# A change to a kernel

A Trainium2 kernel in raw Bass. Each change is traced through the code before it is run; then its result is given, and at the end why.

## The inputs

From the reference program:

~~~python
kernel_name = 'mk_seq_preln_d2_jaxref_r4_2d83eb'
~~~

The reference program's inputs, by name, type and shape:

~~~text
L0_attn_x: float32 [2, 1024, 512]
L0_attn_Wq: float32 [16, 512, 32]
L0_attn_bq: float32 [16, 32]
L0_attn_Wk: float32 [16, 512, 32]
L0_attn_bk: float32 [16, 32]
L0_attn_Wv: float32 [16, 512, 32]
L0_attn_bv: float32 [16, 32]
L0_attn_Wo: float32 [512, 512]
L0_attn_bo: float32 [512]
L0_ffn_gate_w: float32 [32, 512]
L0_ffn_w_gate_proj: float32 [32, 192, 512]
L0_ffn_w_up_proj: float32 [32, 192, 512]
L0_ffn_w_down_proj: float32 [32, 512, 192]
L1_attn_w_in: float32 [2048, 512]
L1_attn_w_param: float32 [2064, 512]
L1_attn_w_out: float32 [512, 1024]
L1_ffn_lut: float32 [16]
L1_ffn_gate_idx: int32 [1376, 512]
L1_ffn_up_idx: int32 [1376, 512]
L1_ffn_down_idx: int32 [512, 1376]
~~~

## The kernel

This version passes the check below. Parts that the changes do not touch are left out, as marked.

~~~python
import math
import concourse.bass as bass
from concourse import mybir
from contextlib import ExitStack
F32 = mybir.dt.float32
I32 = mybir.dt.int32
ALU = mybir.AluOpType
ACT = mybir.ActivationFunctionType
AX = mybir.AxisListType
P = 128
N_TOK = 2048
D = 512
KD = D // P
TILES = N_TOK // P
GROUP = 512
# ... lines 16 to 23 left out
HEADS = 16
DH = D // HEADS
BATCH = 2
T = N_TOK // BATCH
# ... lines 28 to 37 left out
    def sem(name):
        taken.append(nc.alloc_semaphore(name))
        return taken[-1]
# ... lines 41 to 46 left out
    x_loaded = [nc.alloc_semaphore(f"x_loaded{q}") for q in range(QUARTERS)]
# ... lines 48 to 60 left out
def layernorm_transposed(nc, name, x_res, x_hi, x_lo, ident, weights, rows_out=None, addends=None):
# ... lines 62 to 65 left out
    with ExitStack() as ctx:
        sb = lambda n, s: ctx.enter_context(nc.sbuf_tensor(f"{name}_{n}", s, F32))
# ... lines 68 to 72 left out
        ps = [ctx.enter_context(nc.psum_tensor(f"{name}_tps{b}", [P, KD, P], F32)) for b in range(2)]
        sem = semaphores(ctx, nc)
        stats_done, aggregated, var_done, std_done, rstd_done, xn_ready, transposed, hi_done, lo_done, w_hi_done, w_lo_done = [
            sem(f"{name}_{n}") for n in ("stats_done", "aggregated", "var_done", "std_done", "rstd_done", "xn_ready", "transposed", "hi_done", "lo_done",
                                         "w_hi_done", "w_lo_done")]
# ... lines 78 to 85 left out
        def staged(n):
            hi = weights[n][1]
# ... lines 88 to 112 left out
        def _(dve):
# ... lines 114 to 126 left out
            def low_part(i):
                dve.wait_ge(hi_done, i + 1)
                toks = slice(i * P, (i + 1) * P)
# ... lines 130 to 150 left out
        def _(act):
            def deviations(q):
                act.wait_ge(var_done, q + 1)
                nc.scalar.activation(std[:, quarter(q)], var_eps[:, quarter(q)], ACT.Sqrt).then_inc(std_done, 1)
            def normalize(i):
                act.wait_ge(shift_ready, i // QT + 1)
                if i >= XB:
                    act.wait_ge(transposed, i - XB + 1)
                    if rows_out is not None:
                        act.wait_ge(rows_stored[i % XB], 16 * (i // XB))
                nc.scalar.activation(xn[:, i % XB, :], x_res[:, i, :], ACT.Identity, bias=shift[:, i:i + 1], scale=rstd[:, i:i + 1]).then_inc(xn_ready, 1)
# ... lines 162 to 177 left out
        def _(pe):
            with pe.Fori(0, TILES // XB) as turn:
                for b in range(XB):
                    i = turn * XB + b
                    pe.wait_ge(xn_ready, i + 1)
                    pe.wait_ge(lo_done, i + 1)
                    for k in range(KD):
                        last = nc.tensor.transpose(ps[b % 2][:, k, :], xn[:, b, k * P:(k + 1) * P], ident[:, :])
                    last.then_inc(transposed, 1)
def attention(nc, x_in, x_res, x_loaded, ident, w, b_qk, b_v, wo, bo, w_raw, w_split):
    qk = {n: nc.dram_tensor(f"{n}_parts", (HEADS, 2, DH, N_TOK), F32).ap() for n in "qk"}
    with ExitStack() as ctx:
        inv_sums = nc.dram_tensor("inv_sums", (HEADS, N_TOK), F32).ap()
# ... lines 191 to 202 stand in the diff
    BUFS = 3
    XB = 2
    SUB = GROUP // P
    PAIR = 2
    PAIRS_OF_TILES = TILES // PAIR
    STAGES = 4
# ... lines 209 to 225 stand in the diff
        sem = semaphores(ctx, nc)
        stats_done, aggregated, var_done, std_done, rstd_done, xn_ready, transposed, x_hi_done, x_lo_done, w_hi_done, w_lo_done = [
            sem("a_ln_" + n) for n in ("stats_done", "aggregated", "var_done", "std_done", "rstd_done", "xn_ready", "transposed", "hi_done", "lo_done",
                                       "w_hi_done", "w_lo_done")]
        w_loaded = [sem(f"a_w_loaded{b}") for b in range(STAGES)]
# ... lines 231 to 239 stand in the diff
            h0 = m % (MT // 2) * HT
            return qk["qk"[m // (MT // 2)]][h0:h0 + HT, part, :, g * GROUP:(g + 1) * GROUP]
        @block.sync
        def _(sp):
# ... lines 244 to 249 left out
            def load_x(q):
                load_quarter(sp, x_in, x_res, q, x_loaded[q])
            load_w(0)
            load_x(1)
            sp.dma_start(bias[:, :], b_qk).then_inc(bias_loaded, 16)
            sp.dma_start(bias_v[:, :], b_v.partition_broadcast(P)).then_inc(bias_loaded, 16)
            load_x(2)
            load_w(1)
            load_x(3)
            load_w(2)
            sp.dma_start(bias_o[:, :], bo.partition_broadcast(P)).then_inc(bias_o_loaded, 16)
# ... lines 261 to 282 stand in the diff
                pe.wait_ge(xn_ready, i + 1)
                if i >= 2:
                    pe.wait_ge(x_lo_done, i - 1)
                for k in range(KD):
                    last = nc.tensor.transpose(ps_x[i % 2][:, k, :], xn[:, i % XB, k * P:(k + 1) * P], ident[:, :])
                last.then_inc(transposed, 1)
            def project(n):
                g, m = STEPS[n]
                if n >= PS:
                    pe.wait_ge(lo_done, n - PS + 1)
                if m == 0:
                    pe.wait_ge(x_lo_done, (g + 1) * SUB)
                if n == 0:
                    pe.wait_ge(w_lo_done, KD)
                if n == MT // 2:
# ... lines 298 to 304 stand in the diff
                    pe.wait_ge(w_lo_done, 2 * KD)
                if t >= 2:
                    pe.wait_ge(v_added, t - 1)
                terms = [(k, x, a) for k in range(KD) for x, a in ((x_hi, w_hi), (x_lo, w_hi), (x_hi, w_lo))]
                for i, (k, x, a) in enumerate(terms):
                    last = nc.tensor.matmul(ps_v[t % 2][:, :], x[:, k, toks(t)], a[:, k, 2 * D:3 * D], start=(i == 0), stop=(i == 3 * KD - 1))
                last.then_inc(v_product, 1)
            for i in range(SUB):
                turn(i)
            for u, (kind, n) in enumerate(UNITS):
                if kind == "qk":
# ... lines 316 to 326 stand in the diff
                act.wait_ge(var_done, p + 1)
                nc.scalar.activation(std[:, pair(p)], var_eps[:, pair(p)], ACT.Sqrt).then_inc(std_done, 1)
# ... lines 329 to 331 left out
            def high_x(i):
                act.wait_ge(transposed, i + 1)
                nc.scalar.copy(x_hi[:, :, toks(i)], ps_x[i % 2][:, :, :]).then_inc(x_hi_done, 1)
            def high_qk(n):
                m = STEPS[n][1]
                act.wait_ge(product, n + 1)
                if n >= BUFS:
                    act.wait_ge(hi_stored[n % BUFS], n // BUFS * 16)
                    act.wait_ge(lo_done, n - BUFS + 1)
                nc.scalar.activation(hi[:, n % BUFS, :], ps[n % PS][:, :], ACT.Identity, bias=bias[:, m:m + 1]).then_inc(hi_done, 1)
            for p in range(2):
                deviations(p)
            for i in range(SUB):
                high_w(i)
                high_x(i)
                if i == 1:
                    deviations(2)
            for n in range(KD, 2 * KD):
                high_w(n)
            act.wait_ge(bias_loaded, 32)
# ... lines 352 to 364 stand in the diff
                if p % PAIR == 0:
                    dve.wait_ge(x_loaded[p // PAIR], 16)
                for i in range(p * PAIR, (p + 1) * PAIR):
                    nc.vector.bn_stats(stats[:, i, :], x_res[:, i, :]).then_inc(stats_done, 1)
                dve.wait_ge(stats_done, (p + 1) * PAIR)
                for i in range(p * PAIR, (p + 1) * PAIR):
                    nc.vector.bn_aggr(mv[:, i, :], stats[:, i, :]).then_inc(aggregated, 1)
                dve.wait_ge(aggregated, (p + 1) * PAIR)
                nc.vector.tensor_scalar_add(var_eps[:, pair(p)], mv[:, pair(p), 1], LN_EPS).then_inc(var_done, 1)
            def normalize(i):
                p = i // PAIR
                if i % PAIR == 0:
                    dve.wait_ge(std_done, p + 1)
                    nc.vector.reciprocal(rstd[:, pair(p)], std[:, pair(p)]).then_inc(rstd_done, 1)
                    dve.wait_ge(rstd_done, p + 1)
                if i >= XB:
                    dve.wait_ge(transposed, i - XB + 1)
                nc.vector.tensor_scalar(xn[:, i % XB, :], x_res[:, i, :], mv[:, i, 0:1], rstd[:, i:i + 1], ALU.subtract, ALU.mult).then_inc(xn_ready, 1)
            def low_x(i):
                dve.wait_ge(x_hi_done, i + 1)
                nc.vector.tensor_tensor(x_lo[:, :, toks(i)], ps_x[i % 2][:, :, :], x_hi[:, :, toks(i)].bitcast(F32), ALU.subtract).then_inc(x_lo_done, 1)
            def low_qk(n):
                m = STEPS[n][1]
                dve.wait_ge(hi_done, n + 1)
                if n >= BUFS:
                    dve.wait_ge(lo_stored[n % BUFS], n // BUFS * 16)
                nc.vector.scalar_tensor_tensor(lo[:, n % BUFS, :], ps[n % PS][:, :], bias[:, m:m + 1],
                                               hi[:, n % BUFS, :].bitcast(F32), ALU.add, ALU.subtract).then_inc(lo_done, 1)
            def add_v(t):
                dve.wait_ge(v_product, t + 1)
                nc.vector.tensor_tensor(v_rows[:, t, :], ps_v[t % 2][:, :], bias_v[:, :], ALU.add).then_inc(v_added, 1)
            for p in range(2):
                pair_moments(p)
            for i in range(SUB + 1):
                normalize(i)
                if i > 0:
                    low_x(i - 1)
                if i == 1:
# ... lines 403 to 425 stand in the diff
    HALF = T // 2
    HB = TB // 2
    CHUNKS = [(s, max(s * P, t0), t0 + HALF - max(s * P, t0)) for t0 in range(0, T, HALF) for s in range((t0 + HALF) // P)]
    LOWER = [(a, tb, 0, (tb + 1) * P) for a in range(BATCH) for tb in reversed(range(HB))]
    UPPER = [(a, tb, c, min(HALF, (tb + 1) * P - c)) for c in range(0, T, HALF) for a in range(BATCH) for tb in reversed(range(HB, TB))]
    ROWS = LOWER + UPPER
    NCH = len(CHUNKS)
    N_LOW = len(LOWER)
    N_Q_UP = N_LOW + BATCH * HB
    PER_UNIT = BATCH * NCH
    RING = 4
    BUFS = 3
    VW = DH + 1
    COL = 64
# ... lines 440 to 447 stand in the diff
        v_pair = [sb(f"v_pair{b}", [P, TILES, VW]) for b in range(E)]
        probs = [[sb(f"probs{a}{b}", [P, HALF]) for b in range(RING)] for a in range(BATCH)]
        y_st, raw_wo = sb("y_st", [P, T]), sb("raw_wo", [P, KD, D])
        neg_max, second = sb("neg_max", [P, BATCH, TB]), sb("second_max", [P, BATCH, HB])
        max_cols = sb("max_cols", [P, HB, P], F32R)
        ident, ident_r = sb("att_ident", [P, P]), sb("ident_r", [P, P], F32R)
        ident_bf, mask, mask_T = sb("ident_bf", [P, P], BF16), sb("causal_mask", [P, P], BF16), sb("causal_mask_T", [P, P], BF16)
        warm = sb("exp_warm", [P, 1])
        raw_gu, raw_dn = [sb(f"e_raw_gu{x}", [P, GU]) for x in range(2)], [sb(f"e_raw_dn{x}", [P, DN]) for x in range(2)]
        gu_parts, dn_parts = [sb(f"e_gu_parts{x}", [P, 2 * GU], F32R) for x in range(2)], sb("e_dn_parts", [P, 3 * D], F32R)
        pb = lambda n, w: ctx.enter_context(nc.psum_tensor(n, [P, w], F32))
        ps_r, ps_c = [pb(f"ps_r{b}", HALF) for b in range(BUFS)], [pb(f"ps_c{b}", HALF) for b in range(BUFS)]
        ps_t, ps_y = pb("ps_turned", HALF), pb("ps_y", HALF)
        sem = semaphores(ctx, nc)
        low_loaded, q_up_loaded, k_up_loaded = [[sem(f"{n}_loaded{b}") for b in range(E)] for n in ("qk_low", "q_up", "k_up")]
        consts, rows_done, max_done, joined, parts_done, turned, shift_ready, cols_done, exp_done, v_ready, pv_done, y_done, y_stored, turns_begun, loads_begun, warmed = [
            sem(n) for n in ("att_consts", "rows_done", "max_done", "max_joined", "max_parts_done", "max_turned", "shift_ready", "cols_done", "exp_done", "v_ready",
                             "pv_done", "y_done", "y_stored", "v_turns_begun", "q_loads_begun", "exp_warmed")]
        gu_loaded, dn_loaded = [sem(f"e_gu_loaded{x}") for x in range(2)], [sem(f"e_dn_loaded{x}") for x in range(2)]
        gu_stored, dn_stored = [sem(f"e_gu_stored{x}") for x in range(2)], sem("e_dn_stored")
        gu_split, dn_split = sem("e_gu_split"), sem("e_dn_split")
        wo_loaded, wo_split = sem("wo_loaded"), sem("wo_split")
        block = ctx.enter_context(nc.Block())
        unit = lambda it, e: it * E + e
        after = lambda it, e: (it, e + 1) if e + 1 < E else (it + 1, 0)
        before = lambda it, e: (it, e - 1) if e > 0 else (it - 1, E - 1)
        @block.gpsimd
        def _(pool):
# ... lines 476 to 479 left out
            pool.memset(raw_gu[0][:, :T], 0.0).then_inc(consts, 1)
            pool.memset(raw_gu[1][:, :T], 1.0).then_inc(consts, 1)
            pool.wait_ge(consts, 6 + E)
            pool.affine_select(out=y_st[:, :], in_=y_st[:, :], compare_op=ALU.is_ge, fill=0.0,
                               base=K_QK + 1, pattern=[[0, T]], channel_multiplier=-1).then_inc(consts, 1)
            pool.affine_select(out=raw_gu[1][:, :T], in_=raw_gu[1][:, :T], compare_op=ALU.is_ge, fill=0.0,
                               base=-K_QK - 2, pattern=[[0, T]], channel_multiplier=1).then_inc(consts, 1)
            pool.affine_select(out=mask[:, :], in_=mask[:, :], compare_op=ALU.is_ge, fill=NEG,
                               base=0, pattern=[[-1, P]], channel_multiplier=1).then_inc(consts, 1)
            pool.affine_select(out=mask_T[:, :], in_=mask_T[:, :], compare_op=ALU.is_ge, fill=NEG,
                               base=0, pattern=[[1, P]], channel_multiplier=-1).then_inc(consts, 1)
# ... lines 491 to 515 stand in the diff
                pool.sem_inc(turns_begun, 1)
# ... lines 517 to 532 stand in the diff
                nc.gpsimd.tensor_copy(hi, raw_dn[x][:, :D]).then_inc(dn_split, 1)
                pool.wait_ge(dn_split, p * 4 + 2)
                pool.sem_inc(turns_begun, 1)
                nc.gpsimd.tensor_tensor(lo, raw_dn[x][:, :D], hi.bitcast(F32), ALU.subtract).then_inc(dn_split, 1)
                pool.wait_ge(dn_split, p * 4 + 3)
                pool.sem_inc(turns_begun, 1)
# ... lines 539 to 560 stand in the diff
            pool.wait_ge(wo_split, 1)
# ... lines 562 to 569 stand in the diff
            def load_q(it, e, half, loaded):
                for row, i, j in ((0, 0, 2), (2, 0, 1)):
                    sp.dma_start(q_st[e][row * DH:(row + j - i) * DH, :, half * HALF:(half + 1) * HALF].bitcast(F32), part("q", unit(it, e), i, j, half)).then_inc(loaded, 16)
            def load_k(it, e, half, loaded):
                for row, i, j in ((0, 0, 1), (1, 0, 2)):
                    sp.dma_start(k_st[e][row * DH:(row + j - i) * DH, :, half * HALF:(half + 1) * HALF].bitcast(F32), part("k", unit(it, e), i, j, half)).then_inc(loaded, 16)
            def after_column(it, e, j):
                sp.wait_ge(cols_done, unit(it, e) * PER_UNIT + (j + 1) * BATCH)
                sp.sem_inc(loads_begun, 1)
            def store(it, e):
                u = unit(it, e)
                sp.wait_ge(y_done, u * 2 + 3)
                sp.sem_inc(loads_begun, 1)
                for a in range(BATCH):
                    toks = slice(a * T, (a + 1) * T)
                    sp.dma_start(yT[bass.ds(u, 1), :, toks].rearrange("h d t -> (h d) t"), y_st[a * COL:a * COL + DH, :]).then_inc(y_stored, 16)
                    sp.dma_start(all_sums[bass.ds(u, 1), toks], y_st[a * COL + DH:a * COL + DH + 1, :]).then_inc(y_stored, 16)
            def body(it, final):
# ... lines 588 to 609 left out
        def _(pe):
            pe.sem_inc(pv_done, BATCH * RING)
            def rows(it, e, n):
                a, tb, c, w = ROWS[n]
                ps = ps_r[n % BUFS]
# ... lines 615 to 641 left out
            def columns(it, e, j, a):
                u = unit(it, e)
                s, t0, width = CHUNKS[j]
                ps = ps_c[(j * BATCH + a) % BUFS]
# ... lines 646 to 667 left out
            def body(it, first, final):
# ... lines 669 to 786 left out
def output_projection(nc, x_res, yT, all_sums, inv_sums, wo_hi, wo_lo):
    SUB = GROUP // P
    STEPS = [(g, k) for g in range(GROUPS) for k in range(KD)]
    with ExitStack() as ctx:
        sb = lambda n, s, dt=F32: ctx.enter_context(nc.sbuf_tensor(n, s, dt))
# ... lines 792 to 797 left out
        sem = semaphores(ctx, nc)
        loaded = [[sem(f"o_loaded{b}{k}") for k in range(KD)] for b in range(2)]
        sums_loaded, inverted, inv_stored, y_ready = sem("sums_loaded"), sem("sums_inverted"), sem("inv_stored"), sem("o_y_ready")
        hi_done, lo_done, product, added = (
            sem("o_hi_done"), sem("o_lo_done"), sem("o_product"), sem("o_added"))
        block = ctx.enter_context(nc.Block())
        toks = lambda g: slice(g * GROUP, (g + 1) * GROUP)
# ... lines 805 to 847 left out
        def _(dve):
# ... lines 849 to 856 left out
            def add(g):
# ... lines 858 to 863 left out
            for n, (g, k) in enumerate(STEPS):
# ... lines 865 to 867 left out
                if k == KD - 1:
                    low_part(n)
                    if g > 0:
                        add(g - 1)
            add(GROUPS - 1)
EXPERTS = 32
TOP_K = 8
INTER_E = 192
# ... lines 876 to 881 stand in the diff
PAD = 2
GU_ROW, DN_ROW = 2 * INTER_E + PAD, D + PAD
GU_ROWS, DN_ROWS = 2 * KD, 3
SLOT = GU_ROWS * GU_ROW + DN_ROWS * DN_ROW
SLOTS = P
BLOCKS = 160
PER_EXPERT = N_TOK // SLOTS
ROW_W = D + EXPERTS
RING = 6
# ... lines 891 to 896 left out
U, X_TURNS = 16, 16
# ... lines 898 to 907 left out
def load_expert(nc, sp, j, block_meta, w_split, ring, gate_up_loaded, down_loaded, free=None):
    NB = BLOCK_COLS * P
    EXPERT_AT, RING_AT, NEW_AT = 0, NB, 2 * NB
    W_UP, DN_AT = 2 * INTER_E, GU_ROWS * GU_ROW
    expert = sp.value_load(block_meta[0:1, bass.ds(j + EXPERT_AT, 1)], min_val=0, max_val=EXPERTS - 1)
    place = sp.value_load(block_meta[0:1, bass.ds(j + RING_AT, 1)], min_val=0, max_val=(RING - 1) * SLOT)
    new = sp.value_load(block_meta[0:1, bass.ds(j + NEW_AT, 1)], min_val=0, max_val=1)
    gate_up = ring[:, bass.ds(place, DN_AT)].rearrange("p (r c) -> p r c", c=GU_ROW)[:, :, :W_UP]
    down = ring[:, DN_AT:][:, bass.ds(place, SLOT - DN_AT)].rearrange("p (r c) -> p r c", c=DN_ROW)[:, :, :D]
# ... lines 917 to 921 left out
        sp.dma_start(dst.bitcast(F32), src, cond=new, bounds_check="skip_entire_dma").then_inc(loaded, 16)
def mixture_of_experts(nc, x_res, ident, gate_wT, w_split, lut, idx, w_ffn):
# ... lines 924 to 927 left out
    with ExitStack() as ctx:
        sb = lambda n, s, dt=F32: ctx.enter_context(nc.sbuf_tensor(n, s, dt))
# ... lines 930 to 933 left out
        gu_loaded, dn_loaded = [[nc.alloc_semaphore(f"m_{n}_loaded{b}") for b in range(U)] for n in ("gate_up", "down")]
        with ExitStack() as first:
            sb_f = lambda n, s: first.enter_context(nc.sbuf_tensor(n, s, F32R))
            x_hi, x_lo = sb_f("m_x_hi", [P, KD, N_TOK]), sb_f("m_x_lo", [P, KD, N_TOK])
# ... lines 938 to 945 left out
def route(nc, x_res, x_hi, x_lo, gw_hi, gw_lo, weight, chosen, ident, zeros, acc, x_rows, acc_ready, pads_ready):
    TAKEN = -3.0e38
    with ExitStack() as ctx:
        sb = lambda n, s: ctx.enter_context(nc.sbuf_tensor(n, s, F32))
        logits, shifted = sb("logits", [P, TILES, EXPERTS]), sb("shifted", [P, TILES, EXPERTS])
        rest = sb("rest", [P, TILES, EXPERTS])
# ... lines 952 to 954 left out
        ps = ctx.enter_context(nc.psum_tensor("ps_logits", [P, TILES, EXPERTS], F32))
        sem = nc.alloc_semaphore
        product, copied, turned, step = sem("logits_done"), sem("logits_copied"), sem("logits_turned"), sem("route_step")
# ... lines 958 to 1002 left out
def dispatch(nc, weight, chosen, x_rows, meta, block_meta, token_of, pads_ready, shared, ring, w_split, gu_loaded, dn_loaded):
    E, C, RT, B = EXPERTS, BLOCK_COLS, 8, 4
    assert N_TOK <= 2048 and max(BLOCKS, SLOTS) <= 2048
    with ExitStack() as ctx:
        sb = lambda n, s, dt=F32: ctx.enter_context(nc.sbuf_tensor("d_" + n, s, dt))
        chosen_bf, before, ones = sb("chosen_bf", [P, TILES, E], BF16), sb("before", [P, P], BF16), sb("ones", [P, P], BF16)
        token_i, block_i, fill_i, turn_i = sb("token_i", [P, TILES], I32), sb("block_i", [P, C], I32), sb("fill_i", [P, PER_EXPERT], I32), sb("turn_i", [P, RT], I32)
        token, block_no, fill, turn_at, one = sb("token", [P, TILES]), sb("block_no", [P, C]), sb("fill", [P, PER_EXPERT]), sb("turn_at", [P, RT]), sb("one", [P, E])
        places_i, places, pad_i, pad_row = sb("places_i", [P, BLOCKS], I32), sb("places", [P, BLOCKS], F16), sb("pad_i", [P, 1], I32), sb("pad_row", [P, 1])
# ... lines 1012 to 1025 left out
        sem = lambda n: new_sem("d_" + n)
# ... lines 1027 to 1179 left out
def experts(nc, x_res, ident, x_rows, acc, block_meta, token_of, w_split, acc_ready, lut, idx, w_ffn, xg_all, ring, gu_loaded, dn_loaded):
    TURNS = 8
    BODIES = BLOCKS // U
    NB = BLOCK_COLS * P
    EXPERT_AT, RING_AT = 0, NB
    GU_HI, GU_LO, DN_AT = 0, KD * GU_ROW, GU_ROWS * GU_ROW
    DN_HI, DN_LO, DN_REST = [DN_AT + n * DN_ROW for n in range(DN_ROWS)]
    W_UP = 2 * INTER_E
    STEPS = 19
    assert BLOCKS % U == 0 and BODIES == EARLY_LOOKUPS and LUT == 16
    with ExitStack() as ctx:
        sb = lambda n, s, dt=F32: ctx.enter_context(nc.sbuf_tensor("m_" + n, s, dt))
        xg = [xg_all[:, b * ROW_W:(b + 1) * ROW_W] for b in range(X_TURNS)]
        x_hi, x_lo = [sb(f"xT_hi{b}", [P, KD, P], F32R) for b in range(2)], [sb(f"xT_lo{b}", [P, KD, P], F32R) for b in range(2)]
# ... lines 1194 to 1202 left out
        sem = lambda n: nc.alloc_semaphore("m_" + n)
        x_loaded, scattered = [sem(f"x_loaded{b}") for b in range(X_TURNS)], [sem(f"scattered{b}") for b in range(TURNS)]
# ... lines 1205 to 1210 left out
        exists = lambda j: not isinstance(j, int) or 0 <= j < BLOCKS
        later = lambda j: not isinstance(j, int) or j > 0
        at = lambda it, b, d, n=TURNS: (it * U + b + d, (b + d) % n, it * (U // n) + (b + d) // n)
# ... lines 1214 to 1247 left out
        def _(pe):
# ... lines 1249 to 1256 left out
            def ring_place(j):
                return pe.value_load(block_meta[0:1, bass.ds(j + RING_AT, 1)], min_val=0, max_val=(RING - 1) * SLOT)
            def up(it, j, b, w, place):
                pe.wait_ge(gu_loaded[w], it * 16 + 16)
                pe.wait_ge(x_lo_done, j + 1)
                if later(j - 1):
                    pe.wait_ge(h_done, j - 1)
                terms = [(x_hi, GU_HI), (x_lo, GU_HI), (x_hi, GU_LO)]
                for n, (k, (x, first)) in enumerate([(k, t) for k in range(KD) for t in terms]):
                    last = nc.tensor.matmul(ps_u[b % 2][:, :W_UP], x[b % 2][:, k, :], ring[:, first + k * GU_ROW:][:, bass.ds(place, W_UP)],
                                            start=(n == 0), stop=(n == 3 * KD - 1))
                last.then_inc(up_done, 1)
            def turn_h(m, b):
                pe.wait_ge(h_done, m + 1)
                if later(m - 1):
                    pe.wait_ge(h_lo_done, m - 1)
# ... lines 1273 to 1280 stand in the diff
                    pe.wait_ge(y_done, m - 1)
                terms = [(h_hi, 0, DN_HI), (h_lo, 0, DN_HI), (h_hi, 0, DN_LO), (h_hi, 1, DN_REST), (h_lo, 1, DN_REST)]
# ... lines 1283 to 1308 stand in the diff
                act.wait_ge(x_turned, m + 1)
                if later(m - 1):
                    act.wait_ge(up_done, m - 1)
                nc.scalar.copy(x_hi[b % 2][:, :, :], ps_x[b % 2][:, :, :]).then_inc(x_hi_done, 1)
# ... lines 1313 to 1327 left out
            def step(it, b):
                nxt, down_of, turn_of, own = [at(it, b, d) for d in (1, -2, -1, 0)]
# ... lines 1330 to 1360 left out
        def _(dve):
# ... lines 1362 to 1378 left out
            def step(it, b):
                nxt, turn_of, own = [at(it, b, d, X_TURNS if d == 0 else TURNS) for d in (1, -1, 0)]
                if exists(nxt[0]):
                    split_x(*nxt[:2])
                if exists(turn_of[0]):
                    split_h(*turn_of[:2])
                if exists(own[0]):
                    weigh(*own[:2])
                    look_up(it, b)
# ... lines 1388 to 1444 left out
CHUNKS = N_TOK // CHUNK_TOK
SEQ_TOK = N_TOK // 2 // S_HEADS
STEPS = SEQ_TOK // CHUNK_TOK
SEQS = 4
S_TOK = SEQS * SEQ_TOK
# ... lines 1450 to 1452 left out
HALF_TOK = S_TOK // HALVES
rows_of = lambda half: slice(half * STATE, (half + 1) * STATE)
def state_space(nc, x_res, ident, expert_sums, w_proj, w_dt, w_out, lut, idx, w_ffn):
    proj = nc.dram_tensor("proj", (M_TILES, P, N_TOK), F32).ap()
# ... lines 1457 to 1459 left out
        sb = lambda n, s: ctx.enter_context(nc.sbuf_tensor(n, s, F32))
# ... lines 1461 to 1473 left out
    toks = slice(half * HALF_TOK, (half + 1) * HALF_TOK)
# ... lines 1475 to 1477 left out
    toks = bass.ds(g * S_TOK + half * HALF_TOK, HALF_TOK)
# ... lines 1479 to 1484 left out
    SUB = GROUP // P
    XB = 4
    PAIR = 2
    PAIRS_OF_TILES = TILES // PAIR
# ... lines 1489 to 1493 left out
        sb = lambda n, s, dt=F32: ctx.enter_context(nc.sbuf_tensor(n, s, dt))
        x_hi, x_lo = sb("s_x_hi", [P, KD, N_TOK], F32R), sb("s_x_lo", [P, KD, N_TOK], F32R)
# ... lines 1496 to 1507 left out
        ps = [ctx.enter_context(nc.psum_tensor(f"s_ps{g}", [P, GROUP], F32)) for g in range(GROUPS)]
# ... lines 1509 to 1512 left out
        sem = semaphores(ctx, nc)
# ... lines 1514 to 1520 left out
        hi_done, lo_done, product, out_done = sem("s_hi_done"), sem("s_lo_done"), sem("s_product"), sem("s_out_done")
# ... lines 1522 to 1524 left out
        z_loaded, step, act_step, turned, cs_stored, numbered = [
            sem(n) for n in ("z_loaded", "decay_step", "decay_act_step", "decay_turned", "cs_stored", "positions_numbered")]
        block = ctx.enter_context(nc.Block())
        pair = lambda p: slice(p * PAIR, (p + 1) * PAIR)
        toks = lambda i: slice(i * P, (i + 1) * P)
# ... lines 1530 to 1626 left out
            def turn(i):
                pe.wait_ge(xn_ready, i + 1)
                if i >= 2:
                    pe.wait_ge(x_lo_done, i - 1)
                for k in range(KD):
                    last = nc.tensor.transpose(ps_x[i % 2][:, k, :], xn[:, i % XB, k * P:(k + 1) * P], ident[:, :])
                last.then_inc(transposed, 1)
# ... lines 1634 to 1681 left out
            def deviations(p):
                act.wait_ge(var_done, p + 1)
                nc.scalar.activation(std[:, pair(p)], var_eps[:, pair(p)], ACT.Sqrt).then_inc(std_done, 1)
# ... lines 1685 to 1690 left out
            def normalize(i):
                act.wait_ge(shift_ready, i // PAIR + 1)
                if i >= XB:
                    act.wait_ge(transposed, i - XB + 1)
                nc.scalar.activation(xn[:, i % XB, :], x_res[:, i, :], ACT.Identity, bias=shift[:, i:i + 1], scale=rstd[:, i:i + 1]).then_inc(xn_ready, 1)
# ... lines 1696 to 1835 left out
    BODIES = S_GROUPS // 2
    with ExitStack() as ctx:
        sb = lambda n, s: ctx.enter_context(nc.sbuf_tensor(n, s, F32))
# ... lines 1839 to 1854 left out
        sem = nc.alloc_semaphore
# ... lines 1856 to 2130 left out
    SUB = GROUP // P
    BODIES = (JT - 1) // 2
# ... lines 2133 to 2137 left out
    gate, up = [flat[n * size:(n + 1) * size].rearrange("(k p i) -> p k i", p=P, i=INTER) for n in range(2)]
    down = flat[2 * size:3 * size].rearrange("(i d) -> i d", d=D)
    with ExitStack() as ctx:
        sb = lambda n, s, dt=F32: ctx.enter_context(nc.sbuf_tensor(n, s, dt))
        x_hi, x_lo = sb("f_x_hi", [P, KD, N_TOK], F32R), sb("f_x_lo", [P, KD, N_TOK], F32R)
# ... lines 2143 to 2152 left out
        sem = nc.alloc_semaphore
        loaded = [sem(f"f_loaded{b}") for b in range(2)]
        stored = sem("out_stored")
        w_hi_done, w_lo_done, up_done, silu_done, h_done, hi_done, lo_done, down_done, added = [
            sem("f_" + n) for n in ("w_hi_done", "w_lo_done", "up_done", "silu_done", "h_done", "hi_done", "lo_done", "down_done", "added")]
# ... lines 2158 to 2197 left out
            def turn(i):
                pe.wait_ge(xn_ready, i + 1)
                if i >= SUB:
                    pe.wait_ge(x_lo_done, i - SUB + 1)
                for k in range(KD):
                    last = nc.tensor.transpose(turned[i % SUB][:, k, :], xn[:, i % SUB, k * P:(k + 1) * P], ident[:, :])
                last.then_inc(transposed, 1)
# ... lines 2205 to 2244 left out
            def body(it, final, begun=1):
                runs = runs_of(final)
                for r in range(runs):
                    if r + 1 < begun:
                        pass
                    elif r + 1 < runs:
                        up_product(it, r + 1)
                    elif not final:
                        up_product(it + 1, 0)
                    down_product(it, r)
# ... lines 2255 to 2283 left out
            def body(it, final):
                for r in range(runs_of(final)):
                    silu_of(it, r)
                    high_h(it, r)
                    if r % GROUPS < PARTS and not final:
                        split_next(split_hi, it, r)
            def deviations(q):
                act.wait_ge(var_done, q + 1)
                nc.scalar.activation(std[:, group_of(q)], var_eps[:, group_of(q)], ACT.Sqrt).then_inc(std_done, 1)
            def high_x(i):
                act.wait_ge(transposed, i + 1)
                nc.scalar.copy(x_hi[:, :, toks_of(i)], turned[i % SUB][:, :, :]).then_inc(x_hi_done, 1)
# ... lines 2296 to 2344 left out
            def body(it, final):
                runs = runs_of(final)
                for r in range(runs):
                    if r > 0:
                        add_run(it, r - 1)
                    hidden(it, r)
                    low_h(it, r)
                    if r % GROUPS < PARTS and not final:
                        split_next(split_lo, it, r)
                add_run(it, runs - 1)
# ... lines 2355 to 2366 left out
            def normalize(i):
                if i >= SUB:
                    dve.wait_ge(transposed, i - SUB + 1)
                nc.vector.tensor_scalar(xn[:, i % SUB, :], x_res[:, i, :], mv[:, i, 0:1], rstd[:, i:i + 1], ALU.subtract, ALU.mult).then_inc(xn_ready, 1)
            def low_x(i):
                dve.wait_ge(x_hi_done, i + 1)
                nc.vector.tensor_tensor(x_lo[:, :, toks_of(i)], turned[i % SUB][:, :, :], x_hi[:, :, toks_of(i)].bitcast(F32), ALU.subtract).then_inc(x_lo_done, 1)
# ... lines 2374 to 2407 left out
        x_res = ctx.enter_context(nc.sbuf_tensor("x_res", [P, TILES, D], F32))
        ident = ctx.enter_context(nc.sbuf_tensor("ident", [P, P], F32))
        w_ffn = nc.dram_tensor("w_ffn", (LOOKUPS, P, LOOKUP), F32).ap()
        x_loaded = load_tokens(nc, t["x"], x_res, ident)
        w_split = nc.dram_tensor("w_split", (EXPERTS, P, W_EXPERT), F32).ap()
# ... lines 2413 to 2460 left out
~~~

## The check

Each version is built for the chip and then run in the instruction-level simulator with its race detector on. The run must end, and the outputs must be finite and agree with the reference within bounds. A version can fail by a data race, a semaphore race, a deadlock, NaN or inf, wrong values, a read of memory that it has not written, or a refusal by the build. The simulator fills memory that was never written with NaN and refuses most reads of bytes that still belong to an earlier tile.

## Change 1, to the kernel above

~~~diff
--- before.py
+++ after.py
@@ -191,12 +191,12 @@
         v_rows = ctx.enter_context(nc.sbuf_tensor("v_rows", [P, TILES, D], F32))
         yT = nc.dram_tensor("yT", (HEADS, DH, N_TOK), F32).ap()
         all_sums = nc.dram_tensor("prob_sums", (HEADS, N_TOK), F32).ap()
-        norm_and_project(nc, x_in, x_res, x_loaded, ident, w, b_qk, b_v, bo, qk, v_rows)
+        norm_and_project(nc, x_in, x_res, x_loaded, ident, w, b_qk, b_v, bo, qk, v_rows, w_raw, w_split)
         wo_hi = ctx.enter_context(nc.sbuf_tensor("wo_hi", [P, KD, D], F32R))
         wo_lo = ctx.enter_context(nc.sbuf_tensor("wo_lo", [P, KD, D], F32R))
         attend(nc, qk, v_rows, yT, all_sums, w_raw, w_split, wo, wo_hi, wo_lo)
         output_projection(nc, x_res, yT, all_sums, inv_sums, wo_hi, wo_lo)
-def norm_and_project(nc, x_in, x_res, x_loaded, ident, w, b_qk, b_v, bo, qk, v_rows):
+def norm_and_project(nc, x_in, x_res, x_loaded, ident, w, b_qk, b_v, bo, qk, v_rows, w_raw, w_split):
     MT = 2 * D // P
     HT = P // DH
     PS = 4
@@ -209,17 +209,25 @@
     STEPS = [(g, m) for g in range(GROUPS) for m in range(MT)]
     V_EVERY = len(STEPS) // TILES
     PIECES = [(c, k) for c in (0, 2, 1) for k in range(KD)]
-    UNITS = [unit for n in range(MT) for unit in ([("qk", n)] if n % V_EVERY < V_EVERY - 1 else [("qk", n), ("v", n // V_EVERY)])]
-    assert len(UNITS) == TILES - SUB and BATCH * T == N_TOK
+    UNITS = [unit for n in range(len(STEPS)) for unit in ([("qk", n)] if n % V_EVERY < V_EVERY - 1 else [("qk", n), ("v", n // V_EVERY)])]
+    PER_TURN = len(UNITS) // TILES
+    RING_X = 2 * GROUP
+    GU, DN = W_GU, W_RAW - W_GU
+    assert PER_TURN * TILES == len(UNITS) and BATCH * T == N_TOK
+    tile_turned = lambda u: SUB + u // PER_TURN if u % PER_TURN == 0 and SUB + u // PER_TURN < TILES else None
+    tile_normalized = lambda u: tile_turned(u + 2)
+    pair_begun = lambda u: tile_turned(u + 4) // PAIR if tile_turned(u + 4) is not None and tile_turned(u + 4) % PAIR == 0 and u > 0 else None
     with ExitStack() as ctx:
         sb = lambda n, s, dt=F32: ctx.enter_context(nc.sbuf_tensor(n, s, dt))
-        x_hi, x_lo = sb("a_x_hi", [P, KD, N_TOK], F32R), sb("a_x_lo", [P, KD, N_TOK], F32R)
+        x_hi, x_lo = sb("a_x_hi", [P, KD, RING_X], F32R), sb("a_x_lo", [P, KD, RING_X], F32R)
         w_hi, w_lo = sb("w_qkv_hi", [P, KD, 3 * D], F32R), sb("w_qkv_lo", [P, KD, 3 * D], F32R)
         stats, mv, xn = sb("a_ln_stats", [P, TILES, 6]), sb("a_ln_mv", [P, TILES, 2]), sb("a_ln_xn", [P, XB, D])
         var_eps, std, rstd = sb("a_ln_var_eps", [P, TILES]), sb("a_ln_std", [P, TILES]), sb("a_ln_rstd", [P, TILES])
         stage = [sb(f"a_stage{b}", [P, D]) for b in range(STAGES)]
         bias, bias_v, bias_o = sb("b_qk_sb", [P, MT]), sb("b_v_sb", [P, D]), sb("b_o_sb", [P, D])
         hi, lo = sb("qk_hi", [P, BUFS, GROUP], F32R), sb("qk_lo", [P, BUFS, GROUP], F32R)
+        raw_gu, raw_dn = sb("p_raw_gu", [P, GU]), sb("p_raw_dn", [P, DN])
+        gu_parts, dn_parts = sb("p_gu_parts", [P, 2 * GU], F32R), sb("p_dn_parts", [P, 3 * D], F32R)
         ps_x = [ctx.enter_context(nc.psum_tensor(f"a_ps_x{b}", [P, KD, P], F32)) for b in range(2)]
         ps = [ctx.enter_context(nc.psum_tensor(f"qk_ps{i}", [P, GROUP], F32)) for i in range(PS)]
         ps_v = [ctx.enter_context(nc.psum_tensor(f"v_ps{i}", [P, D], F32)) for i in range(2)]
@@ -231,9 +239,12 @@
         bias_o_loaded, bias_loaded, product, hi_done, lo_done, v_product, v_added = (
             sem("bias_o_loaded"), sem("bias_loaded"), sem("qk_product"), sem("qk_hi_done"), sem("qk_lo_done"), sem("v_product"), sem("v_added"))
         hi_stored, lo_stored = [sem(f"qk_hi_stored{b}") for b in range(BUFS)], [sem(f"qk_lo_stored{b}") for b in range(BUFS)]
+        gu_loaded, dn_loaded, gu_split, dn_split, gu_stored, dn_stored = [
+            sem("p_" + n) for n in ("gu_loaded", "dn_loaded", "gu_split", "dn_split", "gu_stored", "dn_stored")]
         block = ctx.enter_context(nc.Block())
         pair = lambda p: slice(p * PAIR, (p + 1) * PAIR)
-        toks = lambda i: slice(i * P, (i + 1) * P)
+        toks = lambda i: slice(i * P % RING_X, i * P % RING_X + P)
+        group_toks = lambda g: slice(g * GROUP % RING_X, g * GROUP % RING_X + GROUP)
         part_of = lambda t, n: t[:, PIECES[n][1], PIECES[n][0] * D:(PIECES[n][0] + 1) * D]
         def home(n, part):
             g, m = STEPS[n]
@@ -261,22 +272,56 @@
             for n in range(len(STEPS)):
                 sp.wait_ge(hi_done, n + 1)
                 sp.dma_start(home(n, 0), hi[:, n % BUFS, :].bitcast(F32)).then_inc(hi_stored[n % BUFS], 16)
+                sp.wait_ge(lo_done, n + 1)
+                sp.dma_start(home(n, 1), lo[:, n % BUFS, :].bitcast(F32)).then_inc(lo_stored[n % BUFS], 16)
             for b in range(BUFS):
                 sp.wait_ge(hi_stored[b], 16 * len(range(b, len(STEPS), BUFS)))
+                sp.wait_ge(lo_stored[b], 16 * len(range(b, len(STEPS), BUFS)))
         @block.gpsimd
         def _(pool):
             def split_w(n):
                 pool.wait_ge(w_hi_done, n + 1)
                 nc.gpsimd.tensor_tensor(part_of(w_lo, n), stage[n % STAGES][:, :], part_of(w_hi, n).bitcast(F32), ALU.subtract).then_inc(w_lo_done, 1)
-            for n in range(2 * KD):
+            def load_gu(p):
+                pool.dma_start(raw_gu[:, :], w_raw[p, :, :GU]).then_inc(gu_loaded, 16)
+            def load_dn(p):
+                pool.dma_start(raw_dn[:, :], w_raw[p, :, GU:]).then_inc(dn_loaded, 16)
+            def split_gate_up(p):
+                hi = gu_parts[:, :GU]
+                pool.wait_ge(gu_loaded, (p + 1) * 16)
+                if p > 0:
+                    pool.wait_ge(gu_stored, p * 16)
+                nc.gpsimd.tensor_copy(hi, raw_gu[:, :]).then_inc(gu_split, 1)
+                pool.wait_ge(gu_split, p * 2 + 1)
+                nc.gpsimd.tensor_tensor(gu_parts[:, GU:], raw_gu[:, :], hi.bitcast(F32), ALU.subtract).then_inc(gu_split, 1)
+                pool.wait_ge(gu_split, p * 2 + 2)
+                pool.dma_start(w_split[p, :, :2 * GU], gu_parts[:, :].bitcast(F32)).then_inc(gu_stored, 16)
+                if p + 1 < SPLIT_EARLY:
+                    load_gu(p + 1)
+            def split_down(p):
+                hi, lo, rest = dn_parts[:, :D], dn_parts[:, D:2 * D], dn_parts[:, 2 * D:]
+                pool.wait_ge(dn_loaded, (p + 1) * 16)
+                if p > 0:
+                    pool.wait_ge(dn_stored, p * 16)
+                nc.gpsimd.tensor_copy(rest, raw_dn[:, D:]).then_inc(dn_split, 1)
+                nc.gpsimd.tensor_copy(hi, raw_dn[:, :D]).then_inc(dn_split, 1)
+                pool.wait_ge(dn_split, p * 4 + 2)
+                nc.gpsimd.tensor_tensor(lo, raw_dn[:, :D], hi.bitcast(F32), ALU.subtract).then_inc(dn_split, 1)
+                pool.wait_ge(dn_split, p * 4 + 3)
+                nc.gpsimd.tensor_tensor(rest[REST_E:, :], raw_dn[REST_E:, D:], rest[REST_E:, :].bitcast(F32), ALU.subtract).then_inc(dn_split, 1)
+                pool.wait_ge(dn_split, p * 4 + 4)
+                pool.dma_start(w_split[p, :, 2 * GU:], dn_parts[:, :].bitcast(F32)).then_inc(dn_stored, 16)
+                if p + 1 < SPLIT_EARLY:
+                    load_dn(p + 1)
+            for n in range(3 * KD):
                 split_w(n)
-            for n in range(len(STEPS)):
-                pool.wait_ge(lo_done, n + 1)
-                pool.dma_start(home(n, 1), lo[:, n % BUFS, :].bitcast(F32)).then_inc(lo_stored[n % BUFS], 16)
-                if n < KD:
-                    split_w(2 * KD + n)
-            for b in range(BUFS):
-                pool.wait_ge(lo_stored[b], 16 * len(range(b, len(STEPS), BUFS)))
+            load_gu(0)
+            load_dn(0)
+            for p in range(SPLIT_EARLY):
+                split_gate_up(p)
+                split_down(p)
+            pool.wait_ge(gu_stored, 16 * SPLIT_EARLY)
+            pool.wait_ge(dn_stored, 16 * SPLIT_EARLY)
         @block.tensor
         def _(pe):
             def turn(i):
@@ -298,7 +343,7 @@
                     pe.wait_ge(w_lo_done, 3 * KD)
                 terms = [(k, a, x) for k in range(KD) for a, x in ((w_hi, x_hi), (w_lo, x_hi), (w_hi, x_lo))]
                 for i, (k, a, x) in enumerate(terms):
-                    last = nc.tensor.matmul(ps[n % PS][:, :], a[:, k, m * P:(m + 1) * P], x[:, k, g * GROUP:(g + 1) * GROUP], start=(i == 0), stop=(i == 3 * KD - 1))
+                    last = nc.tensor.matmul(ps[n % PS][:, :], a[:, k, m * P:(m + 1) * P], x[:, k, group_toks(g)], start=(i == 0), stop=(i == 3 * KD - 1))
                 last.then_inc(product, 1)
             def values(t):
                 if t == 0:
@@ -316,11 +361,8 @@
                     project(n)
                 else:
                     values(n)
-                turn(SUB + u)
-            for n in range(MT, len(STEPS)):
-                project(n)
-                if n % V_EVERY == V_EVERY - 1:
-                    values(n // V_EVERY)
+                if tile_turned(u) is not None:
+                    turn(tile_turned(u))
         @block.scalar
         def _(act):
             def deviations(p):
@@ -352,13 +394,12 @@
             for u, (kind, n) in enumerate(UNITS):
                 if kind == "qk":
                     high_qk(n)
-                high_x(SUB + u)
-                if u % PAIR == 1 and u // PAIR + 3 < PAIRS_OF_TILES:
-                    deviations(u // PAIR + 3)
+                if tile_turned(u) is not None:
+                    high_x(tile_turned(u))
+                if pair_begun(u) is not None:
+                    deviations(pair_begun(u))
                 if 1 <= u <= KD:
                     high_w(2 * KD + u - 1)
-            for n in range(MT, len(STEPS)):
-                high_qk(n)
         @block.vector
         def _(dve):
             def pair_moments(p):
@@ -403,23 +444,21 @@
                     pair_moments(2)
             dve.wait_ge(bias_loaded, 32)
             for u, (kind, n) in enumerate(UNITS):
-                i = SUB + u
-                if u % PAIR == 0 and u // PAIR + 3 < PAIRS_OF_TILES:
-                    pair_moments(u // PAIR + 3)
-                if i + 1 < TILES:
-                    normalize(i + 1)
+                if pair_begun(u) is not None:
+                    pair_moments(pair_begun(u))
+                if tile_normalized(u) is not None and u > 0:
+                    normalize(tile_normalized(u))
                 if kind == "qk":
                     low_qk(n)
                 else:
                     add_v(n)
-                low_x(i)
-            dve.wait_ge(bias_o_loaded, 16)
-            for n in range(MT, len(STEPS)):
-                low_qk(n)
-                if n - MT < TILES:
-                    nc.vector.tensor_tensor(x_res[:, n - MT, :], x_res[:, n - MT, :], bias_o[:, :], ALU.add)
-                if n % V_EVERY == V_EVERY - 1:
-                    add_v(n // V_EVERY)
+                if tile_turned(u) is not None:
+                    low_x(tile_turned(u))
+                if u == len(UNITS) - TILES:
+                    dve.wait_ge(bias_o_loaded, 16)
+                if u >= len(UNITS) - TILES:
+                    t = u - (len(UNITS) - TILES)
+                    nc.vector.tensor_tensor(x_res[:, t, :], x_res[:, t, :], bias_o[:, :], ALU.add)
 def attend(nc, qk, v_rows, yT, all_sums, w_raw, w_split, wo, wo_hi, wo_lo):
     E = 2
     BODIES = HEADS // E
@@ -440,8 +479,10 @@
     K_QK = 3 * DH
     GU, DN = W_GU, W_RAW - W_GU
     FROM_POOL = 11 + E
+    PER_TURN, HEADS_PER_TURN = 6, 4
+    TURNS = HEADS // HEADS_PER_TURN
     CONSTS = FROM_POOL + 4 + 2 * E
-    assert len(ROWS) == PER_UNIT and NCH == 12 and N_LOW == 8 and EXPERTS == 2 * HEADS
+    assert len(ROWS) == PER_UNIT and NCH == 12 and N_LOW == 8 and EXPERTS - SPLIT_EARLY == PER_TURN * TURNS
     with ExitStack() as ctx:
         sb = lambda n, s, dt=F32: ctx.enter_context(nc.sbuf_tensor(n, s, dt))
         q_st, k_st = [sb(f"q_st{b}", [P, BATCH, T], F32R) for b in range(E)], [sb(f"k_st{b}", [P, BATCH, T], F32R) for b in range(E)]
@@ -491,25 +532,24 @@
             pool.affine_select(out=ident[:, :], in_=ident[:, :], compare_op=ALU.not_equal, fill=1.0,
                                base=0, pattern=[[-1, P]], channel_multiplier=1).then_inc(consts, 1)
             pool.wait_ge(consts, CONSTS)
-            start = lambda it, e: isinstance(it, int) and it == 0 and e == 0
+            begins = lambda it, n: isinstance(it, int) and it == 0 and n == 0
             def load_gu(p, x):
-                pool.dma_start(raw_gu[x][:, :], w_raw[bass.ds(p, 1), :, :GU].rearrange("e p c -> p (e c)")).then_inc(gu_loaded[x], 16)
+                pool.dma_start(raw_gu[x][:, :], w_raw[bass.ds(p + SPLIT_EARLY, 1), :, :GU].rearrange("e p c -> p (e c)")).then_inc(gu_loaded[x], 16)
             def load_dn(p, x):
-                pool.dma_start(raw_dn[x][:, :], w_raw[bass.ds(p, 1), :, GU:].rearrange("e p c -> p (e c)")).then_inc(dn_loaded[x], 16)
-            def take_v(it, e):
-                u = unit(it, e)
-                if not (isinstance(it, int) and it == 0):
+                pool.dma_start(raw_dn[x][:, :], w_raw[bass.ds(p + SPLIT_EARLY, 1), :, GU:].rearrange("e p c -> p (e c)")).then_inc(dn_loaded[x], 16)
+            def take_v(it, h):
+                u = it * HEADS_PER_TURN + h
+                if not begins(it, h // E):
                     pool.wait_ge(pv_done, (u - 1) * PER_UNIT + BATCH * RING)
                     pool.sem_inc(turns_begun, 1)
-                nc.gpsimd.tensor_copy(v_pair[e][:, :, :DH], v_rows[:, :, bass.ds(u * DH, DH)]).then_inc(v_ready, 1)
-            def split_gate_up(it, e, x, final):
-                u = unit(it, e)
-                p = u * 2 + x
+                nc.gpsimd.tensor_copy(v_pair[h % E][:, :, :DH], v_rows[:, :, bass.ds(u * DH, DH)]).then_inc(v_ready, 1)
+            def split_gate_up(it, n, final):
+                p, x, turn = it * PER_TURN + n, n % 2, it * (PER_TURN // 2) + n // 2
                 hi = gu_parts[x][:, :GU]
-                pool.wait_ge(gu_loaded[x], u * 16 + 16)
+                pool.wait_ge(gu_loaded[x], turn * 16 + 16)
                 pool.sem_inc(turns_begun, 1)
-                if not start(it, e):
-                    pool.wait_ge(gu_stored[x], u * 16)
+                if not begins(it, n // 2):
+                    pool.wait_ge(gu_stored[x], turn * 16)
                     pool.sem_inc(turns_begun, 1)
                 nc.gpsimd.tensor_copy(hi, raw_gu[x][:, :]).then_inc(gu_split, 1)
                 pool.wait_ge(gu_split, p * 2 + 1)
@@ -517,16 +557,15 @@
                 nc.gpsimd.tensor_tensor(gu_parts[x][:, GU:], raw_gu[x][:, :], hi.bitcast(F32), ALU.subtract).then_inc(gu_split, 1)
                 pool.wait_ge(gu_split, p * 2 + 2)
                 pool.sem_inc(turns_begun, 1)
-                pool.dma_start(w_split[bass.ds(p, 1), :, :2 * GU].rearrange("e p c -> p (e c)"), gu_parts[x][:, :].bitcast(F32)).then_inc(gu_stored[x], 16)
-                if not final:
+                pool.dma_start(w_split[bass.ds(p + SPLIT_EARLY, 1), :, :2 * GU].rearrange("e p c -> p (e c)"), gu_parts[x][:, :].bitcast(F32)).then_inc(gu_stored[x], 16)
+                if not (final and n >= PER_TURN - 2):
                     load_gu(p + 2, x)
-            def split_down(it, e, x, final):
-                u = unit(it, e)
-                p = u * 2 + x
+            def split_down(it, n, final):
+                p, x, turn = it * PER_TURN + n, n % 2, it * (PER_TURN // 2) + n // 2
                 hi, lo, rest = dn_parts[:, :D], dn_parts[:, D:2 * D], dn_parts[:, 2 * D:]
-                pool.wait_ge(dn_loaded[x], u * 16 + 16)
+                pool.wait_ge(dn_loaded[x], turn * 16 + 16)
                 pool.sem_inc(turns_begun, 1)
-                if not (start(it, e) and x == 0):
+                if not begins(it, n):
                     pool.wait_ge(dn_stored, p * 16)
                     pool.sem_inc(turns_begun, 1)
                 nc.gpsimd.tensor_copy(rest, raw_dn[x][:, D:]).then_inc(dn_split, 1)
@@ -539,22 +578,22 @@
                 nc.gpsimd.tensor_tensor(rest[REST_E:, :], raw_dn[x][REST_E:, D:], rest[REST_E:, :].bitcast(F32), ALU.subtract).then_inc(dn_split, 1)
                 pool.wait_ge(dn_split, p * 4 + 4)
                 pool.sem_inc(turns_begun, 1)
-                pool.dma_start(w_split[bass.ds(p, 1), :, 2 * GU:].rearrange("e p c -> p (e c)"), dn_parts[:, :].bitcast(F32)).then_inc(dn_stored, 16)
-                if not final:
+                pool.dma_start(w_split[bass.ds(p + SPLIT_EARLY, 1), :, 2 * GU:].rearrange("e p c -> p (e c)"), dn_parts[:, :].bitcast(F32)).then_inc(dn_stored, 16)
+                if not (final and n >= PER_TURN - 2):
                     load_dn(p + 2, x)
             def body(it, final):
-                for e in range(E):
-                    take_v(it, e)
-                    for x in range(2):
-                        split_gate_up(it, e, x, final and e == E - 1)
-                        split_down(it, e, x, final and e == E - 1)
+                for h, splits in enumerate(((0,), (1, 2), (3,), (4, 5))):
+                    take_v(it, h)
+                    for n in splits:
+                        split_gate_up(it, n, final)
+                        split_down(it, n, final)
             for x in range(2):
                 load_gu(x, x)
                 load_dn(x, x)
             body(0, False)
-            with pool.Fori(1, BODIES - 1) as it:
+            with pool.Fori(1, TURNS - 1) as it:
                 body(it, False)
-            body(BODIES - 1, True)
+            body(TURNS - 1, True)
             pool.wait_ge(wo_loaded, 16)
             pool.sem_inc(turns_begun, 1)
             nc.gpsimd.tensor_copy(wo_hi[:, :, :], raw_wo[:, :, :]).then_inc(wo_split, 1)
@@ -562,8 +601,8 @@
             pool.sem_inc(turns_begun, 1)
             nc.gpsimd.tensor_tensor(wo_lo[:, :, :], raw_wo[:, :, :], wo_hi[:, :, :].bitcast(F32), ALU.subtract).then_inc(wo_split, 1)
             for x in range(2):
-                pool.wait_ge(gu_stored[x], 16 * HEADS)
-            pool.wait_ge(dn_stored, 16 * EXPERTS)
+                pool.wait_ge(gu_stored[x], 16 * PER_TURN // 2 * TURNS)
+            pool.wait_ge(dn_stored, 16 * PER_TURN * TURNS)
         @block.sync
         def _(sp):
             part = lambda n, u, i, j, half: qk[n][bass.ds(u, 1), i:j, :, :].rearrange("h a d (b t) -> (h a d) b t", b=BATCH)[:, :, half * HALF:(half + 1) * HALF]
@@ -876,6 +915,7 @@
 REST_E = INTER_E - P
 W_GU = KD * 2 * INTER_E
 REST_W = D
+SPLIT_EARLY = 8
 W_RAW = W_GU + D + REST_W
 HALF_W = W_GU + D
 W_EXPERT = 2 * HALF_W + REST_W
@@ -1273,8 +1313,7 @@
                 for c in range(2):
                     last = nc.tensor.transpose(ps_h[b % 2][:, c, :P], h[b % 2][:, c * P:(c + 1) * P], ident[:, :])
                 last.then_inc(h_turned, 1)
-            def down(m, b, w, turn):
-                place = ring_place(m)
+            def down(m, b, w, turn, place):
                 pe.wait_ge(dn_loaded[w], turn * 16 + 16)
                 pe.wait_ge(h_lo_done, m + 1)
                 if later(m - 1):
@@ -1283,26 +1322,29 @@
                 for n, (a, c, first) in enumerate(terms):
                     last = nc.tensor.matmul(ps_y[b % 2][:, :], a[b % 2][:, c, :], ring[:, first:][:, bass.ds(place, D)], start=(n == 0), stop=(n == len(terms) - 1))
                 last.then_inc(down_done, 1)
-            def step(it, b):
+            def step(it, b, places):
                 nxt, down_of, turn_of, own = [at(it, b, d, X_TURNS if d == 1 else TURNS) for d in (1, -2, -1, 0)]
                 if exists(own[0]):
-                    place = ring_place(own[0])
+                    places.append(ring_place(own[0]))
                 if exists(nxt[0]):
                     turn_x(*nxt)
                 if exists(down_of[0]):
-                    down(*down_of[:2], *at(it, b, -2, U)[1:])
+                    down(*down_of[:2], *at(it, b, -2, U)[1:], places[-3 if exists(own[0]) else b - 2] if b >= 2 or not exists(own[0]) else ring_place(down_of[0]))
                 if exists(turn_of[0]):
                     turn_h(*turn_of[:2])
                 if exists(own[0]):
-                    up(it, *own[:2], b, place)
+                    up(it, *own[:2], b, places[-1])
             turn_x(0, 0, 0)
+            places = []
             for b in range(U):
-                step(0, b)
+                step(0, b, places)
             with pe.Fori(1, BODIES - 1) as it:
+                places = []
                 for b in range(U):
-                    step(it, b)
+                    step(it, b, places)
+            places = []
             for j in range(BLOCKS - U, BLOCKS + 2):
-                step(j // U, j % U)
+                step(j // U, j % U, places)
         @block.scalar
         def _(act):
             def split_x(m, b):
~~~

### Trace

1. Inventory, in diff order.
   - `norm_and_project` gains `w_raw, w_split`.
   - `UNITS` now covers all of `STEPS`. `tile_turned`, `tile_normalized` and `pair_begun` are new. `x_hi`/`x_lo` shrink to `RING_X` = 1024 tokens. New buffers are `raw_gu`, `raw_dn`, `gu_parts` and `dn_parts`.
   - Six semaphores `p_*` are added; `toks` wraps; `group_toks` is new.
   - SP now stores `lo` as well. Pool does 12 `split_w`, then splits experts 0..7.
   - PE, Act and DVE loops follow the new unit order, and the `bias_o` adds move.
   - `attend`: Pool handles 24 experts in `TURNS` = 4 turns; `take_v`, the splits and the final waits change.
   - `experts`: PE keeps ring places in the list `places`.

2. Unit numbers. `MT` = 8, `STEPS` has 32 entries, `V_EVERY` = 2. The units run qk0, qk1, v0, qk2, qk3, v1, up to qk31, v15: 48 in all. `PER_TURN` = 3 and 3·16 = 48, so the assert holds. `tile_turned` gives u=0 tile 4, u=3 tile 5, u=33 tile 15. `tile_normalized` with `u > 0` gives u=1 tile 5, u=4 tile 6, u=31 tile 15; tile 4 comes from the prologue `range(SUB + 1)`. `pair_begun` gives u=2 pair 3, u=8 pair 4, 14, 20, then u=26 pair 7. Every tile and pair appears exactly once.

3. Does the x ring overwrite tokens still needed? Tile 8 wraps to slot 0, where tile 0 lay. PE turns tile 8 at u=12, after qk8. Group 0 is read by qk0..7 and v0..3, units 0..11. `high_x(8)` waits `transposed` ≥ 9, and the Trainium skill (TensorE page) says matmuls start and complete in program order, so all group 0 reads have finished. `low_x(8)` waits `x_hi_done` ≥ 9, behind the same event. Tile 12 is turned at u=24, after units 12..23 of group 1. `low_x(0)`'s read of slot 0 is covered by `turn(8)` waiting `x_lo_done` ≥ 7. Closed.

4. Is new data there before PE reads it? `project` at m=0 waits `x_lo_done` ≥ (g+1)·4. Group 1 starts at u=12 and tile 7 is turned at u=9; group 2 at u=24, tile 11 at u=21; group 3 at u=36, tile 15 at u=33. `values(t)` sits at unit 3t+2, after the m=0 wait of group t//4. `group_toks(3)` = 512:1024, slots of tiles 12..15. The orders agree and no wait looks ahead.

5. Could the normalization chain cycle? DVE does pair 3 moments at u=2; Act does `deviations(3)` at u=2 with no later dependency; DVE `normalize(6)` at u=4 waits `std_done` ≥ 4. `normalize(i)` waits `transposed` ≥ i-1: for i=6, tile 4, turned at u=0. PE `turn(6)` at u=6 needs `xn_ready` ≥ 7, from u=4, and `x_lo_done` ≥ 5, from u=0. Last: `normalize(15)` at u=31, `turn(15)` at u=33. `x_loaded` is waited on at even pairs, 4 and 6 included. No cycle.

6. QKV splits and stores. Act issues `high_w(8..11)` at u=1..4; Pool runs `split_w(8..11)` directly after. PE demands `w_lo_done` ≥ 12 at n=4, unit 6; Act's earlier units need only qk0..3. The `load_w` body is left out, but its calls are unchanged. SP waits `hi_done` n+1, stores, waits `lo_done` n+1, stores. `low_qk(n)` reuses slot n%3 only after `lo_stored` ≥ n//3·16, so one transfer per semaphore is in flight. The end waits on both cover 11, 11 and 10 stores. SP starts them through HWDGE, with no cast since `lo` is bitcast. Closed.

7. Early expert splits. For p=0: `gu_loaded` ≥ 16, copy, `gu_split` ≥ 1, subtract, ≥ 2, store, reload. For p=7: loaded ≥ 128, `gu_stored` ≥ 112, split counts 15 and 16, no reload. The reload follows the wait for the last read. In `split_down`, `dn_split` steps 4p+2, +3, +4 separate dependent Pool instructions; the first two write disjoint parts. `REST_E` = 64 on both inputs. All operands are SBUF, legal for Pool. Widths: `GU` 1536, `DN` 1024, stored 3072 and 1536, matching `W_EXPERT`. End waits are 128 each. `w_raw` is only a parameter; in the printed code it was already read without any wait, and no printed line writes it.

8. Space. The ring saves 2·4·1024·4 = 32768 bytes per partition. Additions are 6144+4096+12288+6144 = 28672. The net is 4096 less.

9. `bias_o` adds touch `x_res[:, t]` at u=32..47. The last reader, `normalize(15)`, is at u=31, and DVE's wait for `x_hi_done` ≥ 16 in `low_x(15)` at u=33 covers it before tile 15's add at u=47; moments end at u=26. Does the final add, which has no increment, reach later phases? `add_v(15)` increments `v_added` to 16, yet PE waits at most for 14; its `v_rows` result is read by Pool in the next block. So the block's end already carries DVE completion in the passing version, and the final add rests on that same boundary.

10. `attend` counts. `take_v`: u = 4·it+h; h=0,1 at it=0 skip; u=2 waits 1·24+8 = 32, that is, unit 0's products plus the initial 8. Parity h%2 equals u%2. Splits: p = 6·it+n, turn = 3·it+n//2. it=0, n=2: loaded[0] ≥ 32, stored[0] ≥ 16. it=2, n=3: p=15, turn 7, loaded[1] ≥ 128. it=3, n=5: p=23, turn 11, loaded[1] ≥ 192, no reload; n=3 reloads p=23. DRAM index p+8 ends at 31. `dn_stored` waits p·16, skipped only at p=0. Final waits: 16·6//2·4 = 192 and 384, both reachable. Splits need only DMAs, so `take_v` cannot form a cycle through them.

11. `places`. it=0, b=2: the list holds 0, 1, 2; `[-3]` is block 0. In the loop b=0,1 load afresh; b=15 takes block own-2. Tail: at j=144,145 fresh loads of 142, 143; at j=160, `places[-2]` is 158; j=161, `places[-1]` is 159. At it=0, b=0,1 nothing is evaluated. Is a held value stale or short of registers? Each comes from its own `value_load`, and the number of loads per body falls from 32 to 18. Live spans lengthen to two blocks; the allocator is not printed, and the Trainium skill does not say its limit.

12. Weighing. No fault followed from any step. The riskiest new access is the wrapped write of `x_hi` by `high_x(8)`, closed by `act.wait_ge(transposed, i + 1)` behind PE's ordered matmuls. A small residue remains for register pressure in `experts`. The forecast is a pass.

Verdict before the run: it passes the check (chance of passing: 88 in 100).

### Result

The version passed the check. It also gave the right result on a Trainium2 chip.

## Why change 1 passed

A near version failed with a data race:

~~~text
RaceCondition: Serialization hazard (Pool instruction with Q7 core 4 reading SBUF partitions 64-79 then Pool instruction with Q7 core 0 reading SBUF partitions 64-79): the earlier instruction is Pool instruction #29 and engine Pool is only synchronized with Pool instructions through #28 when the current instruction issues; two Q7 cores both reading, or both writing, the same 16 SBUF partitions at the same time can corrupt data and hang the Pool engine (seen on trn2 hardware). Make the Pool engine wait for the earlier instruction's completion before it issues the current one.
Earlier instruction:
[cut]
~~~

From that version to this one:

~~~diff
--- before.py
+++ after.py
@@ -308,4 +308,5 @@
                 pool.wait_ge(dn_split, p * 4 + 2)
                 nc.gpsimd.tensor_tensor(lo, raw_dn[:, :D], hi.bitcast(F32), ALU.subtract).then_inc(dn_split, 1)
+                pool.wait_ge(dn_split, p * 4 + 3)
                 nc.gpsimd.tensor_tensor(rest[REST_E:, :], raw_dn[REST_E:, D:], rest[REST_E:, :].bitcast(F32), ALU.subtract).then_inc(dn_split, 1)
                 pool.wait_ge(dn_split, p * 4 + 4)
~~~

The easiest place to break is the end of the new `split_down`. The `lo` subtract reads `raw_dn[:, :D]` and `hi` from partition 0, so Q7 core 4 serves partitions 64-79. The last subtract reads `raw_dn[REST_E:, D:]` and `rest[REST_E:, :]`. `REST_E = INTER_E - P` is 192 - 128 = 64, and cores are counted from the operand's start partition, so core 0 now reads 64-79. Their columns are disjoint and neither needs the other's result. The line between them, `pool.wait_ge(dn_split, p * 4 + 3)`, makes Pool wait for the `lo` subtract to complete.

The near version differs only by lacking that line. Its message names core 4 reading 64-79, then core 0 reading 64-79, with Pool synchronized only through #28. Instruction #29 is likely the `lo` subtract; the message as printed does not name the operands. The deciding rule, that two cores may not both read or both write the same 16 partitions at once, comes from the message. The Trainium skill (GPSIMD engine reference) supplies only the base: consecutive Pool instructions are no barrier between cores. After the last subtract, `pool.wait_ge(dn_split, p * 4 + 4)` separates it from the next split's full-height copy.

The trace in hindsight. The forecast was right. Step 7 reached the deciding waits but gave a false ground: "`dn_split` steps 4p+2, +3, +4 separate dependent Pool instructions". At 4p+3 the two are independent: one writes `lo`, the other reads and writes `rest` and reads the other half of `raw_dn`. The wait is needed because the start partition moves from 0 to 64. The trace noted `REST_E` = 64 and never recounted the cores, so this risk was not closed for its true reason.

The other recounted numbers hold: 48 units, a net 4096 bytes less, waits of 192 and 384, and 18 loads. Step 9 inferred what the block's end orders, and step 11 left the register allocator open. The passing result settles both for this version, and the chip run gave the right result.

To carry over. When consecutive Pool compute instructions start at different partitions, recount which Q7 core serves each 16-partition slice, and check for a completion wait between them even where their data are disjoint.
